# A change to a kernel

A Trainium2 kernel in raw Bass. Each change is traced through the code before it is run; then its result is given, and at the end why.

## The inputs

From the reference program:

~~~python
kernel_name = 'mk_adaln_attn_ffn_d1_seqx_r4_f1e08c'
~~~

The reference program's inputs, by name, type and shape:

~~~text
x: float32 [32, 64, 1024]
itok_B_0_15: int32 [32]
itok_B_0_7: int32 [32]
itok_B_2182_4065: int32 [32]
_lenS: int32 [32]
L0_cond_weights: float32 [16, 64, 64]
L0_attn_scales_q: float32 [8, 4096]
L0_attn_scales_k: float32 [8, 1024]
L0_attn_scales_v: float32 [8, 1024]
L0_attn_scales_o: float32 [32, 1024]
L0_attn_qw_q: int32 [1024, 4096]
L0_attn_qw_k: int32 [1024, 1024]
L0_attn_qw_v: int32 [1024, 1024]
L0_attn_qw_o: int32 [4096, 1024]
L0_cond2_W_sess: float32 [8, 64, 128]
L0_cond2_b_sess: float32 [8, 128]
L0_cond2_W2: float32 [128, 64]
L0_cond2_b2: float32 [64]
L0_ffn_W_base: float32 [1024, 1024]
L0_ffn_b_base: float32 [1024]
L0_ffn_W_router: float32 [8, 1024]
L0_ffn_A: float32 [8, 16, 1024]
L0_ffn_B: float32 [8, 1024, 16]
~~~

## The kernel

This version passes the check below. Parts that the changes do not touch are left out, as marked.

~~~python
import math
from contextlib import ExitStack
import concourse.bass as bass
from concourse import mybir
B, SEQ, H = 32, 64, 1024
TOK = B * SEQ
HD, NH, NKV = 128, 32, 8
REP = NH // NKV
HID, NEXP, RANK = 128, 8, 16
P = 128
KT = H // P
CH = 512
NC = TOK // CH
CB = CH // SEQ
CT = CH // P
NT = TOK // P
UNITS = ("k", 0, 1, "v", 2, 3)
NU, NI = 4, 2
V_AT = UNITS.index("v")
NKT = NI * KT
NADD = NI * (KT - 1)
ROPED = [u for u in UNITS if u != "v"]
WO_PIECES = 2 * REP
QKV_PIECES = 2 * NU
PIECES = WO_PIECES + QKV_PIECES
INT_PIECES = 2 * NI
YT = 2 * CT
TILES_FIRST = 4
W_BITS = 11
H_BITS = 14
QKV_DOWN = 2.0 ** -26
# ... lines 32 to 38 stand in the diff
          w_sess, b_sess, w2, b2, w_base_t, b_base, w_router_t, a_t, b_cat,
          rope_cos, rope_sin, neg_mask, ident16, ident32, row_of, t_of, tri, out):
    f32, f16, i32 = mybir.dt.float32, mybir.dt.float16, mybir.dt.int32
    ALU, ACT, X = mybir.AluOpType, mybir.ActivationFunctionType, mybir.AxisListType.X
    MAX = bass.bass_isa.ReduceOp.max
    ds = bass.ds
    ctx = ExitStack()
    with ctx:
        def sb(name, shape, dt):
            return ctx.enter_context(nc.sbuf_tensor(name, shape, dt))
        def pb(name, shape=(P, CH), dt=f32):
# ... lines 50 to 52 left out
        y = sb("y", [P, NT, H], f32)
        hid = sb("hid", [P, 2, KT, TOK], f16)
        QKV_END = 2 * KT * P * NU
        INT_END = QKV_END + KT * P * NI
        ACC_END = INT_END + 2 * CH * NI
# ... lines 58 to 65 left out
        work = sb("work", [P, 5632], f32)
        stage = work[:, 0:2048].rearrange("p (s w n) -> p s w n", s=2, w=2)
        w32 = work[:, 2048:3072].rearrange("p (s n) -> p s n", s=2)
        ra = work[:, 3072:4096].rearrange("p (s n) -> p s n", s=2)
        rb = work[:, 4096:4608]
        sm = work[:, 4608:5632].rearrange("p (h b s) -> p h b s", h=2, b=CB)
        qb = sb("qb", [P, 2, 2, CB, 2, SEQ], f16)
        kb = sb("kb", [P, 2, CH], f16)
        vb = sb("vb", [P, 2, CT, HD], f16)
        pp = sb("pp", [P, 2, CH], f16)
        pt = sb("pt", [P, 2, CT, P], f16)
        cb = sb("cb", [P, 2, REP, CH], f16)
        rmax = sb("rmax", [P, 2, CB], f32)
        rsum = sb("rsum", [P, 2, CB], f32)
        rinv = sb("rinv", [P, 2, CB], f32)
        cos_t = sb("cos_t", [P, SEQ], f32)
        sin_t = sb("sin_t", [P, SEQ], f32)
        mask_t = sb("mask_t", [P, SEQ], f32)
# ... lines 84 to 91 stand in the diff
        cidx = sb("cidx", [1, B], i32)
        sidx = sb("sidx", [1, B], i32)
        raw = hid[:, :, :, :].bitcast(f32).rearrange("p l k t -> p (l k t)")
        wc = cb[:, :, :, :].bitcast(f32).rearrange("p a h c -> p (a h c)").rearrange("p (i d) -> p i d", i=NT)
        tile_buf = [small[:, 0:CH], misc[:, 0:CH]]
        pj = [pb("pj0"), pb("pj1")]
        sa, sbk, ex = pb("sa"), pb("sbk"), pb("ex")
# ... lines 99 to 104 stand in the diff
                   stat_w stat_x stat_c2 stat_wb stat_x1 top_w top_x top_c2 top_wb top_x1
                   scal w_scales_ready h_scale_ready scales_ready
                   cond_done cond_hi cond_split
                   dq_scaled dq_hi w_ready int_in int_ready int_raw_in int_scaled kt_done kt_read added acc_read
                   proj_done proj_read rope_sum rope_hi qk_ready v_hi
                   scores_done masked rowmaxed shifted exps summed inverted probs probs_hi probs_split
                   tp_done pt_copied pv_done ctx_hi ctx_split o_done y_added wb_read
                   wsess_in masks_made wsess_masked onehot_made bias_done bias_ready c2_in small_split small_hi
# ... lines 113 to 116 left out
        S = {n: sem(n) for n in names.split()}
# ... lines 118 to 120 left out
        wb_in = [sem("wb_in0"), sem("wb_in1")]
        wf_in = [sem("wf_in0"), sem("wf_in1")]
        block = ctx.enter_context(nc.Block())
        arena = wts[:, :].bitcast(f32)
# ... lines 125 to 137 stand in the diff
        lg = vm[:, 0:128].rearrange("p (t e) -> p t e", t=NT)
        le = vm[:, 128:256].rearrange("p (t e) -> p t e", t=NT)
        rk = vm[:, 256:384].rearrange("p (t e) -> p t e", t=NT)
# ... lines 141 to 143 left out
        bb = [kb[:, :, :].bitcast(f32).rearrange("p l t -> p (l t)"),
              vb[:, :, :, :].bitcast(f32).rearrange("p l t d -> p (l t d)")]
        src_tmp = [[pp[:, :, :].bitcast(f32).rearrange("p l t -> p (l t)"),
                    pt[:, :, :, :].bitcast(f32).rearrange("p l t n -> p (l t n)")], bb]
        def xpart(c, part):
            return hid[:, part, :, CH * c:CH * (c + 1)]
        def source_dst(i, kh, part):
            return hid[:, part, 4 * kh:4 * kh + 4, P * i:P * (i + 1)]
        id32 = small[:, 0:128]
        w2_t = small[:, 128:192]
        b2_t = small[:, 192:256]
        wr_t = small[:, 256:320].rearrange("p (k e) -> p k e", k=KT)
        tri_t = small[:, 320:384]
        row_t = small[:, 384:385]
        tt_t = small[:, 385:393]
        len_t = small[:, 393:409].bitcast(i32)
        seq_t = small[:, 409:441].bitcast(i32)
        ids_t = small[0:NEXP, 441:473].bitcast(i32)
        bias_t = small[:, 473:505]
        bs_t = misc[0:NEXP, 0:128]
        hot_t = misc[0:NEXP, 128:160]
        cm_t = misc[:, 160:176]
        tm_t = misc[:, 192:448].rearrange("p (k b) -> p k b", k=KT)
        w2h = misc[:, 448:512].bitcast(f16).rearrange("p (l s) -> p l s", l=2)
        wrh = misc[:, 512:576].bitcast(f16).rearrange("p (l k e) -> p l k e", l=2, k=KT)
# ... lines 169 to 175 stand in the diff
        def roped_index(j):
            return sum(1 for u in UNITS[:j] if u != "v")
        lg_bank = tp[:, :, :, :].bitcast(f32).rearrange("p l t n -> p (l t n)")
        base_bank = [cx[0], cx[1], sa, ex]
        gate_bank = [sbk, pj[0]]
        h_bank = [[cx[0], cx[1]], [pj[0], pj[1]]]
# ... lines 182 to 188 left out
        def w_out_piece(n, part):
            half, h = n // REP, n % REP
            return w_out[:, h, part, 512 * half:512 * half + 512]
        def out_tile(t):
            return t % CT, t // CT
        def small_parts():
            return ((lambda part: w2h[:, part, :], w2_t, col(SC2 + 2)),
# ... lines 196 to 202 stand in the diff
            return range(min(NKT, TILES_FIRST + 2 * t), min(NKT, TILES_FIRST + 2 * t + 2))
        def cond_bank(n):
            return cond_banks[n % len(cond_banks)]
        def ctx_src(e):
            return cx[e][:, :].rearrange("p (m s) -> p m s", s=SEQ)
        def ctx_columns(e, j):
            return cx[e][:, :].rearrange("p (h j s) -> p j h s", h=2, s=SEQ)[:, j]
        def ctx_dst(h, e, part):
            return cb[:, part, 2 * h:2 * h + 2, :].rearrange("p h (j e s) -> p e (h j) s", e=2, s=SEQ)[:, e]
        ACT_CHUNKS = 2
        def load_cond(queue, i, odd, c):
            s = queue.value_load(cidx[0:1, ds(i * 2 + odd, 1)], min_val=0, max_val=15)
            queue.dma_start(wc[SEQ * odd:SEQ * (odd + 1), ds(i, 1), SEQ * odd:SEQ * (odd + 1)],
                            cond_w[ds(s, 1), :, :].rearrange("a c d -> c a d")).then_inc(wc_in[c], 16)
        @block.sync
        def _(sp):
# ... lines 219 to 224 left out
            sp.sem_inc(S["o_done"], YT)
            sp.sem_inc(S["y_added"], YT)
            at = [0]
            def load_stats(src, n, name, place=raw):
                sp.dma_start(place[:, at[0]:at[0] + n], src).then_inc(S[name], 16)
# ... lines 230 to 236 left out
            sp.dma_start(sidx[:, :], ids_rep[0:1, :]).then_inc(S["idx_in"], 16)
            def load_x(c):
                sp.dma_start(y[:, CT * c:CT * (c + 1), :],
                             x[CH * c:CH * (c + 1), :].rearrange("(i p) n -> p i n", p=P)).then_inc(x_in[c], 16)
            load_x(0)
            def load_piece(g, z):
                slot = z % 2
                if isinstance(g, int):
                    if PIECES * g + z >= 2:
                        sp.wait_ge(S["dq_scaled"], PIECES * g + z - 1)
                else:
                    sp.wait_ge(S["dq_scaled"], g * PIECES + (z - 1))
                if z < QKV_PIECES:
# ... lines 250 to 253 left out
                    src = qw[rows:rows + 4 * P, ds(col, HD)].rearrange("(k p) n -> p k n", p=P)
                    scale = s[4 * half:4 * half + 4, ds(col, HD)].partition_broadcast(P)
                    shape = "p (k n) -> p k n"
                    sp.dma_start(stage[:, slot, 0, :].bitcast(i32).rearrange(shape, k=4), src).then_inc(staged[slot], 16)
                    sp.dma_start(stage[:, slot, 1, :].rearrange(shape, k=4), scale).then_inc(staged[slot], 16)
                else:
                    half, h = (z - QKV_PIECES) // REP, (z - QKV_PIECES) % REP
                    src = q_o[ds(g * (REP * HD) + h * HD, HD), half * 512:half * 512 + 512]
                    scale = s_o[ds(g * REP + h, 1), half * 512:half * 512 + 512].rearrange("a n -> (a n)").partition_broadcast(P)
                    sp.dma_start(stage[:, slot, 0, :].bitcast(i32), src).then_inc(staged[slot], 16)
                    sp.dma_start(stage[:, slot, 1, :], scale).then_inc(staged[slot], 16)
            def load_int(g, p):
                rows, at = 4 * P * (p % 2), g * (REP * HD) + (REP - NI + p // 2) * HD
                if not isinstance(g, int) or p:
                    sp.wait_ge(S["int_ready"], INT_PIECES * g + p)
                sp.dma_start(int_stage[:, :].rearrange("p (k n) -> p k n", k=4),
                             q_q[rows:rows + 4 * P, ds(at, HD)].rearrange("(k p) n -> p k n", p=P)).then_inc(S["int_in"], 16)
            def load_int_scales(g):
                at = g * HD
                if not isinstance(g, int):
                    sp.wait_ge(S["int_scaled"], g * 1)
                sp.dma_start(int_raw[:, :], s_q_cols[ds(at, HD), :]).then_inc(S["int_raw_in"], 16)
            sp.wait_ge(S["idx_in"], 32)
            sp.wait_ge(S["wc_zero"], 1)
            for c in range(NC):
                with sp.Fori(CT * c, CT * (c + 1)) as i:
# ... lines 280 to 282 left out
                if c + 1 < NC:
                    load_x(c + 1)
                if c == 0:
# ... lines 286 to 296 stand in the diff
                        load_int_scales(g)
# ... lines 298 to 325 stand in the diff
                    sp.wait_ge(S["wf_split"], z - 1)
                dst = wstage[:, z % 2, :]
                if z < A_PIECES:
                    dst = dst.rearrange("p (k n) -> p k n", k=4)
                    src = a_t[CH * z:CH * (z + 1), :].rearrange("(k p) n -> p k n", p=P)
                else:
                    k, n0 = (z - A_PIECES) // 2, 512 * (z % 2)
                    src = w_base_t[P * k:P * (k + 1), n0:n0 + 512]
                sp.dma_start(dst, src).then_inc(wf_in[z % 2], 16)
                if z == 1:
                    sp.wait_ge(S["o_done"], YT + YT * NKV * NC)
                    sp.dma_start(bc_t, b_cat).then_inc(S["bcat_in"], 16)
            sp.wait_ge(S["xf_split"], 2 * NT)
            for n in range(2):
                sp.dma_start(bb[n], b_base[512 * n:512 * (n + 1)].partition_broadcast(P)).then_inc(S["bb_in"], 16)
            for t in range(NT):
                sp.wait_ge(S["result"], 2 * (t + 1))
                sp.dma_start(out[P * t:P * (t + 1), :], y[:, t, :]).then_inc(S["stored"], 16)
            sp.wait_ge(S["stored"], 16 * NT)
        FIRST_PIECES = ((0,), (), (), (2,))
        @block.gpsimd
        def _(gp):
            gp.memset(wc, 0.0).then_inc(S["wc_zero"], 1)
            def over_partitions(ready, count, lo, hi, done):
                gp.wait_ge(S[ready], count)
                gp.partition_all_reduce(top[:, lo:hi], stat[:, lo:hi], P, MAX).then_inc(S[done], 1)
# ... lines 352 to 354 left out
            with gp.Fori(0, NC * NKV) as s:
                for n in range(NKT):
# ... lines 357 to 360 left out
                    gp.wait_ge(S["kt_read"], NKT * s + (n + 1))
# ... lines 362 to 375 left out
        def _(dve):
# ... lines 377 to 381 left out
            def dequant_scale(g, z):
                slot = z % 2
                dve.wait_ge(staged[slot], 32 * (PIECES // 2) * g + 32 * (z // 2 + 1))
                if not isinstance(g, int) or PIECES * g + z >= 2:
                    dve.wait_ge(S["w_ready"], PIECES * g + (z - 1))
                dve.scalar_tensor_tensor(out=w32[:, slot, :], in0=stage[:, slot, 0, :].bitcast(i32), scalar=-8.0,
                                         in1=stage[:, slot, 1, :], op0=ALU.add, op1=ALU.mult).then_inc(S["dq_scaled"], 1)
# ... lines 389 to 392 left out
            def dequant_split(g, z):
                scale = UNIT_SCALE[UNITS[z // 2]] if z < QKV_PIECES else col(S4 + 3)
                dve.wait_ge(S["dq_hi"], PIECES * g + z + 1)
                dve.scalar_tensor_tensor(out=piece_dst(z, 1), in0=w32[:, z % 2, :], scalar=scale,
                                         in1=piece_dst(z, 0), op0=ALU.mult, op1=ALU.subtract).then_inc(S["w_ready"], 1)
# ... lines 398 to 402 left out
            def absmax(to, src, axis=X):
                return dve.tensor_reduce(to, src, axis, ALU.max, apply_absolute_value=True)
# ... lines 405 to 410 left out
            at = 0
# ... lines 412 to 415 left out
            def scale_ints(g):
                dve.wait_ge(S["int_raw_in"], 16 * g + 16)
                if not isinstance(g, int):
                    dve.wait_ge(S["kt_read"], NKT * NC * g)
                dve.tensor_scalar(int_scale[:, :], int_raw[:, :], UNIT_SCALE[0], None, ALU.mult).then_inc(S["int_scaled"], 1)
            def chunk_max(c):
                dve.wait_ge(x_in[c], 16)
                absmax(stat[:, T_X + c:T_X + c + 1], y[:, CT * c:CT * (c + 1), :].rearrange("p i n -> p (i n)")).then_inc(S["stat_x"], 1)
# ... lines 424 to 437 left out
            for c in range(NC):
                for k in range(KT):
# ... lines 440 to 443 left out
                    t = slice(CH * c, CH * (c + 1))
# ... lines 445 to 450 left out
            def score_factors():
                link(dve.tensor_scalar(col(A, NC), col(ISH, NC), 1.0 / QKV_DOWN, None, ALU.mult))
                link(dve.tensor_scalar(col(QS, NC), col(A, NC), col(IS4), None, ALU.mult))
                link(dve.tensor_scalar(col(KS, NC), col(A, NC), col(IS4 + 1), HD ** -0.5, ALU.mult, ALU.mult))
                link(dve.tensor_tensor(col(F_SCORE, NC), col(QS, NC), col(KS, NC), ALU.mult))
# ... lines 456 to 466 stand in the diff
                last.then_inc(S["stat_c2"], 1)
            def small_scales():
                dve.wait_ge(S["top_wb"], 1)
                dve.wait_ge(S["top_c2"], 2)
                dve.tensor_copy(col(M + 3), top[:, T_WB:T_WB + 1])
                link(dve.tensor_copy(col(M, 3), top[:, T_A:T_A + 3]))
                pow2(SC2, ISC2, col(M, 4), 4, 8, H_BITS).then_inc(S["scales_ready"], 1)
                dve.wait_ge(S["scales_ready"], 1)
            def small_operands():
                for n, (dst, src, scale) in enumerate(small_parts()):
                    dve.wait_ge(S["small_hi"], n + 1)
                    dve.scalar_tensor_tensor(out=dst(1), in0=src, scalar=scale, in1=dst(0), op0=ALU.mult,
                                             op1=ALU.subtract).then_inc(S["small_split"], 1)
                dve.tensor_scalar(hot_t, ids_t, row_t[0:NEXP, :], None, ALU.is_equal).then_inc(S["onehot_made"], 1)
                dve.tensor_scalar(cm_t, len_t, row_t, None, ALU.is_gt)
                dve.tensor_tensor(tm_t, seq_t.unsqueeze(1).broadcast_to([P, KT, B]), tt_t.unsqueeze(2).broadcast_to([P, KT, B]),
                                  ALU.is_gt).then_inc(S["masks_made"], 1)
            def mask_sessions():
                dve.wait_ge(S["masks_made"], 1)
                dve.wait_ge(S["wsess_in"], 16 * B)
                dve.tensor_tensor(ws, ws, cm_t.unsqueeze(2).broadcast_to([P, NT, HID]), ALU.mult).then_inc(S["wsess_masked"], 1)
            def tables(t, b):
                return t[:, :].unsqueeze(1).broadcast_to([P, b, SEQ])
# ... lines 490 to 493 left out
                return qb[:, u // 2, part, :, u % 2, :]
            def rope(p4, j):
# ... lines 496 to 502 stand in the diff
                    read, read_count = "acc_read", NI * NC * g + (NI * c + j - NU + 1)
                a = ra[:, roped_index(j) % 2, :].rearrange("p (b s) -> p b s", b=CB)
                b = rb[:, :].rearrange("p (b s) -> p b s", b=CB)
                src = bank[:, :].rearrange("p (b s) -> p b s", b=CB)
                dve.wait_ge(S[ready], count)
                if not isinstance(g, int) or m >= 2:
                    dve.wait_ge(S["qk_ready"], m - (1 if roped_index(j) else 0))
                dve.tensor_tensor(a, src, tables(cos_t, CB), ALU.mult)
                half = HD // 2
                if not isinstance(g, int) or m >= 1:
                    dve.wait_ge(S["rope_sum"], m)
                dve.tensor_tensor(b[0:half], src[half:HD], sin_t[half:HD, :].unsqueeze(1).broadcast_to([half, CB, SEQ]), ALU.mult)
                dve.tensor_tensor(b[half:HD], src[0:half], sin_t[0:half, :].unsqueeze(1).broadcast_to([half, CB, SEQ]),
                                  ALU.mult).then_inc(S[read], 1)
                dve.wait_ge(S[read], read_count)
                dve.tensor_tensor(a, a, b, ALU.add).then_inc(S["rope_sum"], 1)
            def rope_split(p4, j):
                g, c = p4
                m = 5 * NC * g + (5 * c + roped_index(j))
                a = ra[:, roped_index(j) % 2, :].rearrange("p (b s) -> p b s", b=CB)
                dve.wait_ge(S["rope_hi"], m + 1)
                dve.tensor_tensor(rope_write(j, 1), a, rope_write(j, 0), ALU.subtract).then_inc(S["qk_ready"], 1)
# ... lines 525 to 531 stand in the diff
                r = 2 * NC * g + (2 * c + h)
                dve.wait_ge(S["scores_done"], r + 1 + 2)
                dve.wait_ge(S["probs_split"], r + 1)
# ... lines 535 to 538 left out
                dve.reduce_max(rmax[:, h, :], sm[:, h, :, :], X).then_inc(S["rowmaxed"], 1)
                dve.wait_ge(S["rowmaxed"], r + 1)
                dve.tensor_tensor(sm[:, h, :, :], sm[:, h, :, :], rmax[:, h, :].unsqueeze(2).broadcast_to([P, CB, SEQ]),
                                  ALU.subtract).then_inc(S["shifted"], 1)
            def soft_norm(g, c, h):
                r = 2 * NC * g + (2 * c + h)
                dve.wait_ge(S["exps"], r + 1)
                dve.reduce_sum(rsum[:, h, :], sm[:, h, :, :], X).then_inc(S["summed"], 1)
                dve.wait_ge(S["summed"], r + 1)
                dve.reciprocal(rinv[:, h, :], rsum[:, h, :]).then_inc(S["inverted"], 1)
                dve.wait_ge(S["inverted"], r + 1)
                dve.scalar_tensor_tensor(out=sm[:, h, :, :], in0=sm[:, h, :, :], scalar=P_UP,
                                         in1=rinv[:, h, :].unsqueeze(2).broadcast_to([P, CB, SEQ]), op0=ALU.mult,
                                         op1=ALU.mult).then_inc(S["probs"], 1)
# ... lines 553 to 557 left out
            def pt_copy(g, c, h):
                r = 2 * NC * g + (2 * c + h)
                dve.wait_ge(S["tp_done"], r + 1 + 2)
                dve.wait_ge(S["pv_done"], r + 2)
                dve.tensor_copy(pt[:, :, :, :].rearrange("p l t n -> p (l t n)"),
                                tp[:, :, :, :].rearrange("p l t n -> p (l t n)")).then_inc(S["pt_copied"], 1)
# ... lines 564 to 570 left out
            def x1_max(c, t):
                dve.wait_ge(S["y_added"], YT * NC * (NKV - 1) + (YT * c + t + 1 + YT))
                i, half = out_tile(t)
                return absmax(x1max[:, YT * c + t:YT * c + t + 1], y[:, CT * c + i, 512 * half:512 * half + 512])
            def add_out(g, c, ahead, between, last=False):
                banks = early_bank if last and c == NC - 2 else out_bank
                for t in range(YT):
                    dve.wait_ge(S["o_done"], YT * NC * g + (YT * c + t + 1 + YT))
                    i, half = out_tile(t)
                    dst = y[:, CT * c + i, 512 * half:512 * half + 512]
                    dve.scalar_tensor_tensor(out=dst, in0=banks[t % len(banks)][:, :], scalar=col(F_OUT + c), in1=dst,
                                             op0=ALU.mult, op1=ALU.add).then_inc(S["y_added"], 1)
                    if last and t:
                        x1_max(c, t - 1)
                    if ahead and t in ROPE_AFTER:
                        j = NU + ROPE_AFTER.index(t)
                        rope(ahead, j)
                        rope_split(ahead, j)
                    between(t)
                if last:
                    return x1_max(c, YT - 1)
            dve.wait_ge(S["consts_in"], 64)
            ROPE_AFTER = (2, 6)
            def step(g, c, ahead, extra, between, last=False):
                if ahead or not last:
                    soft_shift(g, c, 0)
                if ahead:
                    rope(ahead, 0)
                if ahead or not last:
                    soft_norm(g, c, 0)
# ... lines 601 to 619 stand in the diff
                    extra(3)
                ctx_lo(g, c, 1)
                if last and c == NC - 2:
                    soft_shift(g, c + 1, 0)
                return add_out(g, c, ahead, between, last)
            def group(g, last=False):
                def nothing(j):
                    pass
                def wo_between(t):
                    if t < 2:
                        dequant(g, PIECES - REP + 2 * t)
# ... lines 631 to 633 left out
                def scales(j):
                    if j == 1:
                        scale_ints(g + 1)
# ... lines 637 to 654 stand in the diff
                    elif t == 6:
# ... lines 656 to 664 stand in the diff
                return end
            for j in range(NU):
                if j == V_AT:
                    v_split((0, 0))
                else:
                    rope((0, 0), j)
# ... lines 671 to 673 left out
            for j in range(NU, NU + NI):
                rope((0, 0), j)
                rope_split((0, 0), j)
            dequant(0, PIECES - REP - 2)
            score_factors()
            with dve.Fori(0, NKV - 1) as g:
                group(g)
            group(NKV - 1, last=True).then_inc(S["x1_maxed"], 1)
            dve.wait_ge(S["x1_maxed"], 1)
            dve.reduce_max(stat[:, T_X1:T_X1 + 1], x1max[:, :], X).then_inc(S["stat_x1"], 1)
# ... lines 684 to 691 left out
            dve.tensor_copy(bias_t, ex[:, 0:B]).then_inc(S["bias_ready"], 1)
            def h2_lo(i):
                for e in range(2):
                    for th in range(2):
                        dve.wait_ge(S["h2_hi"], 4 * i + 2 * e + th + 1)
                        t = slice(512 * th, 512 * th + 512)
                        dve.scalar_tensor_tensor(out=h2[i % 2][:, 1, e, t], in0=g32[:, e, t], scalar=col(SH2),
                                                 in1=h2[i % 2][:, 0, e, t], op0=ALU.mult, op1=ALU.subtract).then_inc(S["h2_split"], 1)
# ... lines 700 to 738 left out
            dve.wait_ge(S["lg_done"], NT)
# ... lines 740 to 761 left out
            dve.tensor_tensor(gates, rk.unsqueeze(3).broadcast_to([P, NT, NEXP, RANK]),
                              di.unsqueeze(2).unsqueeze(3).broadcast_to([P, NT, NEXP, RANK]), ALU.mult).then_inc(S["route_ready"], 1)
# ... lines 764 to 769 left out
            for n in range(2 * NT):
                dst = y[:, n // 2, 512 * (n % 2):512 * (n % 2) + 512]
# ... lines 772 to 775 left out
                dve.tensor_tensor(dst, dst, bb[n % 2], ALU.add).then_inc(S["result"], 1)
        @block.scalar
        def _(act):
# ... lines 779 to 782 left out
            def dequant_hi(g, z):
                scale = UNIT_SCALE[UNITS[z // 2]] if z < QKV_PIECES else col(S4 + 3)
                act.wait_ge(S["dq_scaled"], PIECES * g + z + 1)
                act.activation(piece_dst(z), w32[:, z % 2, :], ACT.Copy, scale=scale).then_inc(S["dq_hi"], 1)
            act.wait_ge(S["idx_in"], 32)
            act.wait_ge(S["wc_zero"], 1)
            for c in range(ACT_CHUNKS):
                with act.Fori(CT * c, CT * (c + 1)) as i:
                    load_cond(act, i, 1, c)
            def int_piece(g, p):
                act.wait_ge(S["int_in"], 16 * INT_PIECES * g + 16 * (p + 1))
                act.activation(w_int[:, p // 2, 4 * (p % 2):4 * (p % 2) + 4, :].rearrange("p k n -> p (k n)"), int_stage[:, :],
                               ACT.Copy, bias=-8.0).then_inc(S["int_ready"], 1)
            for c in range(NC):
                act.wait_ge(S["h_scale_ready"], c + 1)
                for k in range(KT):
                    n = c * KT + k
                    act.wait_ge(S["cond_done"], n + 1)
                    act.activation(hid[:, 0, k, CH * c:CH * (c + 1)], cond_bank(n)[:, :], ACT.Copy,
                                   scale=col(SH + c)).then_inc(S["cond_hi"], 1)
                act.wait_ge(S["w_scales_ready"], 1)
# ... lines 804 to 810 stand in the diff
                a = ra[:, roped_index(j) % 2, :].rearrange("p (b s) -> p b s", b=CB)
                u = UNITS[j]
                dst = kb[:, 0, :].rearrange("p (b s) -> p b s", b=CB) if u == "k" else qb[:, u // 2, 0, :, u % 2, :]
                act.wait_ge(S["rope_sum"], m + 1)
                act.wait_ge(S["scores_done"], 2 * NC * g + 2 * c + 2)
                act.activation(dst, a, ACT.Copy).then_inc(S["rope_hi"], 1)
            def v_hi(p4):
# ... lines 818 to 824 stand in the diff
                act.activation(sm[:, h, :, :], sm[:, h, :, :], ACT.Exp).then_inc(S["exps"], 1)
            def prob_hi(g, c, h):
                r = 2 * NC * g + (2 * c + h)
                act.wait_ge(S["probs"], r + 1)
                act.wait_ge(S["tp_done"], r + 2)
                act.activation(pp[:, 0, :], sm[:, h, :, :].rearrange("p b s -> p (b s)"), ACT.Copy).then_inc(S["probs_hi"], 1)
            def ctx_hi(g, c, h):
                r = 2 * NC * g + (2 * c + h)
                act.wait_ge(S["pv_done"], r + 1 + 2)
                act.wait_ge(S["o_done"], YT * NC * g + YT * c + YT)
                for e in range(2):
                    act.activation(ctx_dst(h, e, 0), ctx_src(e), ACT.Copy, scale=1.0 / P_UP).then_inc(S["ctx_hi"], 1)
            def read_tile(p4, n):
                g, c = p4
                i, k = n // KT, n % KT
                first = isinstance(g, int) and g == c == 0
# ... lines 841 to 843 left out
                act.wait_ge(S["kt_done"], NKT * NC * g + (NKT * c + n + 1))
                if k == 0:
                    dst = acc[:, i, :]
                    if not first:
                        act.wait_ge(S["acc_read"], NI * NC * g + (NI * c + i - 1))
                else:
                    dst = tile_buf[a % 2]
                    if not first or a >= 2:
                        act.wait_ge(S["added"], NADD * NC * g + (NADD * c + a - 1))
                act.activation(dst, tile_bank(n, first)[:, :], ACT.Copy, scale=int_scale[:, n:n + 1]).then_inc(S["kt_read"], 1)
            def step(g, c, ahead, extra, tail, last=False):
# ... lines 855 to 858 left out
                if ahead:
                    rope_hi(ahead, 0)
                    extra(0)
                prob_hi(g, c, 1)
# ... lines 863 to 871 stand in the diff
                if last and c == NC - 2:
                    exps(g, c + 1, 0)
                for t in range(YT):
                    if ahead:
                        for n in tiles_at(t):
                            read_tile(ahead, n)
                        if t - 1 in (2, 6):
                            rope_hi(ahead, NU + (2, 6).index(t - 1))
                    if t:
                        tail(t - 1)
                tail(YT - 1)
            def group(g, last=False):
                def nothing(j=0):
# ... lines 885 to 888 left out
                def wo_tail(t):
                    if t == 0:
                        act.wait_ge(S["o_done"], YT * NC * g + YT)
                    if t < 2:
                        pair(g, PIECES - REP + 2 * t)
                def next_int(p):
                    act.wait_ge(S["kt_done"], NKT * NC * g + (NKT * (NC - 1) + KT * (p // 2 + 1)))
                    int_piece(g + 1, p)
                def nxt_tail(t):
                    if t in (0, 1, 4, 5):
                        j = (0, 1, 4, 5).index(t)
                        act.wait_ge(S["proj_done"], NU * NC * g + (NU * (NC - 1) + j + 1))
# ... lines 901 to 905 left out
                def wo_next(t):
                    if t in (4, 5):
                        act.wait_ge(S["o_done"], YT * NC * g + (YT * (NC - 1) + YT + CT))
                        pair(g + 1, QKV_PIECES + 2 * (t - 4))
                def small_tail(t):
                    if t == YT - 1:
                        act.wait_ge(S["scales_ready"], 1)
                        for dst, src, scale in small_parts():
                            act.activation(dst(0), src, ACT.Copy, scale=scale).then_inc(S["small_hi"], 1)
                for c in range(NC):
                    ahead = (g, c + 1) if c + 1 < NC else (None if last else (g + 1, 0))
                    if last:
                        step(g, c, ahead, nothing, (wo_tail, nothing, nothing, small_tail)[c], last)
                    else:
                        step(g, c, ahead, ints if c == 3 else nothing, (wo_tail, nothing, nxt_tail, wo_next)[c])
            for j in range(NU):
                if j == V_AT:
                    v_hi((0, 0))
                else:
                    rope_hi((0, 0), j)
# ... lines 926 to 931 stand in the diff
                rope_hi((0, 0), j)
            for z in (PIECES - REP - 2, PIECES - REP - 1):
                dequant_hi(0, z)
            with act.Fori(0, NKV - 1) as g:
                group(g)
            group(NKV - 1, last=True)
            act.wait_ge(S["bias_ready"], 1)
            act.wait_ge(S["h2_scale_ready"], 1)
            def wf_hi(z):
                act.wait_ge(wf_in[z % 2], 16 * (z // 2 + 1))
                act.activation(wf_dst(z, 0), wstage[:, z % 2, :], ACT.Copy, scale=wf_scale(z)).then_inc(S["wf_hi"], 1)
            def source_hi(i):
                for kh in range(2):
                    act.wait_ge(S["src_ready"], 2 * i + kh + 1)
                    act.activation(source_dst(i, kh, 0), src_tmp[i % 2][kh].rearrange("p (k t) -> p k t", k=4),
                                   ACT.Copy).then_inc(S["xf_hi"], 1)
            def copy_lora(c):
                act.wait_ge(S["lora_done"], CT * (c + 1))
                act.activation(hw[:, CH * c:CH * (c + 1)], ex[:, :], ACT.Copy).then_inc(S["lora_copied"], 1)
            for i in range(NT):
# ... lines 952 to 960 left out
                for n, (e, th) in enumerate(tiles):
                    act.wait_ge(S["gelu_done"], 4 * i + n + 1)
                    act.activation(h2[i % 2][:, 0, e, 512 * th:512 * th + 512], g32[:, e, 512 * th:512 * th + 512],
                                   ACT.Copy, scale=col(SH2)).then_inc(S["h2_hi"], 1)
# ... lines 965 to 978 left out
        def _(pe):
# ... lines 980 to 990 left out
                    last.then_inc(S["cond_done"], 1)
            PARTS = ((0, 0), (0, 1), (1, 0))
            def project(p4, j):
# ... lines 994 to 1004 stand in the diff
                            for lw, lh in PARTS:
                                last = mm(bank[:, P * i:P * (i + 1)], hid[:, lw, k, CH * c + P * i:CH * c + P * (i + 1)],
                                          w_qkv[:, j, lh, k, :], start=(k == 0 and (lw, lh) == (0, 0)),
                                          stop=(k == KT - 1 and (lw, lh) == (1, 0)))
                else:
                    for k in range(KT):
                        for lw, lh in PARTS:
                            last = mm(bank[:, :], w_qkv[:, j, lw, k, :], hid[:, lh, k, CH * c:CH * (c + 1)],
                                      start=(k == 0 and (lw, lh) == (0, 0)), stop=(k == KT - 1 and (lw, lh) == (1, 0)))
                last.then_inc(S["proj_done"], 1)
            def project_tile(p4, n):
                g, c = p4
                i, k = n // KT, n % KT
                first = isinstance(g, int) and g == c == 0
                if k % 4 == 0:
                    pe.wait_ge(S["int_ready"], INT_PIECES * g + (2 * i + k // 4 + 1))
# ... lines 1021 to 1027 stand in the diff
                   stop=True).then_inc(S["kt_done"], 1)
            def scores(g, c, h, early=False):
                pe.wait_ge(S["qk_ready"], 5 * NC * g + (5 * c + (3, 5)[h]))
                pe.wait_ge(S["y_added"], YT * NC * g + YT * c + (0 if early else (YT - 2, YT)[h]))
                for b in range(CB):
                    for lq, lk in PARTS:
                        last = mm(score_bank[h][:, SEQ * b:SEQ * (b + 1)], qb[:, h, lq, b, :, :].rearrange("p h s -> p (h s)"),
                                  kb[:, lk, SEQ * b:SEQ * (b + 1)], start=(lq, lk) == (0, 0), stop=(lq, lk) == (1, 0))
# ... lines 1036 to 1044 left out
            def weigh_values(g, c, h):
                r = 2 * NC * g + (2 * c + h)
                pe.wait_ge(S["proj_read"], NU * NC * g + (NU * c + V_AT + 1))
# ... lines 1048 to 1057 left out
            def project_out(g, c, ahead, early=False):
                banks = early_bank if early else out_bank
                for t in range(YT):
# ... lines 1061 to 1066 left out
                    if t % CT == 0:
                        pe.wait_ge(S["w_ready"], PIECES * g + (QKV_PIECES + REP * (1 + t // CT)))
                    if t == 1 and not early:
                        pe.wait_ge(S["masked"], 2 * NC * g + (2 * c + 2))
                    if t == 0 or t >= len(banks):
                        pe.wait_ge(S["y_added"], YT * NC * g + (YT * c + YT + (t - len(banks) + 1 if t else -1)))
# ... lines 1073 to 1105 left out
            pe.wait_ge(S["consts_in"], 64)
            pe.wait_ge(S["cond_split"], NC * KT)
            for j in range(NU):
# ... lines 1109 to 1114 stand in the diff
            pe.wait_ge(S["onehot_made"], 1)
            pe.wait_ge(S["y_added"], YT * NC * NKV + YT - 1)
            mm(ex[:, 0:B], bs_t, hot_t, start=True, stop=True).then_inc(S["bias_done"], 1)
            pe.wait_ge(S["wsess_masked"], 1)
            def hidden2(i):
                for e in range(2):
                    rows = slice(SEQ * e, SEQ * (e + 1))
                    if i == 0 and e == 1:
                        pe.wait_ge(S["y_added"], YT * NC * NKV + YT)
                    for th in range(2):
                        if i:
                            pe.wait_ge(S["gelu_done"], 4 * (i - 1) + 2 * e + th + 1)
                        mm(h_bank[e][th][:, :], ws[rows, i, :], y[rows, i, 512 * th:512 * th + 512],
                           start=True, stop=True).then_inc(S["hid_done"], 1)
            def sources(i):
                pe.wait_ge(S["h2_split"], 4 * (i + 1))
                for kh in range(2):
                    if i:
                        pe.wait_ge(S["src_biased"], 2 * (i - 1) + kh + 1)
                    for kk in range(4):
                        for e in range(2):
                            k = 4 * kh + kk
                            at = SEQ * (2 * kk + e)
# ... lines 1138 to 1188 left out
            for c in range(NC):
                if c >= 2:
                    pe.wait_ge(S["lora_ready"], c - 1)
                for i in range(CT):
                    last = mm(gate_bank[c % 2][:, P * i:P * (i + 1)], gates[:, CT * c + i, :, :].rearrange("p e r -> p (e r)"),
                              id32, start=True, stop=True)
                last.then_inc(S["wexp_done"], 1)
            for n in range(2 * NT):
                if n >= 4:
                    base(n)
                pe.wait_ge(S["lora_ready"], n // YT + 1)
# ... lines 1200 to 1245 left out
~~~

## The check

Each version is built for the chip and then run in the instruction-level simulator with its race detector on. The run must end, and the outputs must be finite and agree with the reference within bounds. A version can fail by a data race, a semaphore race, a deadlock, NaN or inf, wrong values, a read of memory that it has not written, or a refusal by the build. The simulator fills memory that was never written with NaN and refuses most reads of bytes that still belong to an earlier tile. The race detector takes semaphore waits and drains, with what follows from them, as order. Queue order serves between TensorE's matmuls and transposes, except in the row-tile case below; on another engine it does not order a compute instruction's write after an earlier compute instruction's read, whatever the distance. It also counts as data races, when nothing orders them, two engines on one PSUM bank and 32-partition quadrant, reads included; two matmuls from different row tiles of one tiling mode into one bank and quadrant; and two Pool instructions in which different Q7 cores both read or both write the same 16 partitions, the cores being counted from each operand's start partition. A wait on an engine's compute instruction covers its earlier compute instructions. Most reads of SBUF or PSUM bytes last written under another tensor's name are refused, padding included.

## Change 1, to the kernel above

~~~diff
--- before.py
+++ after.py
@@ -32,7 +32,7 @@
 P_UP = 2.0 ** 14
 TINY = 2.0 ** -100
 EXPONENT = 0x7F800000
-WB_STATS = KT
+WB_STATS = 2 * KT
 WB_PIECES = 2 * KT
 A_PIECES = 2
 def build(nc, x, cond_rep, ids_rep, seq_rep, len_rep, cond_w, s_q, s_q_cols, s_k, s_v, s_o, q_q, q_k, q_v, q_o,
@@ -84,8 +84,9 @@
         id16 = sb("id16", [P, P], f16)
         small = sb("small", [P, 512], f32)
         misc = sb("misc", [P, 640], f32)
-        stat = sb("stat", [P, 32], f32)
-        top = sb("top", [P, 32], f32)
+        stat = sb("stat", [P, 17 + WB_STATS], f32)
+        top = sb("top", [P, 17], f32)
+        wbmax = stat[:, 17:17 + WB_STATS]
         x1max = sb("x1max", [P, NC * YT], f32)
         sc = sb("sc", [P, 80], f32)
         bits = sb("bits", [P, 16], i32)
@@ -99,6 +100,7 @@
         tp = pb("tp", (P, 2, CT, P), f16)
         cx = [pb("cx0"), pb("cx1")]
         score_bank = [sbk, sa]
+        unit_bank = [pj[0], pj[1], ex, pj[0]]
         out_bank = [ex, sa, sbk]
         early_bank = [ex, cx[0], cx[1]]
         names = """consts_in idx_in stats_in stats2_in wc_zero
@@ -125,13 +127,13 @@
         wb16 = wts[:, 0:2 * KT * H].rearrange("p (l k n) -> p l k n", l=2, k=KT)
         a16 = wts[:, 2 * KT * H:2 * KT * H + 2 * KT * P].rearrange("p (l k n) -> p l k n", l=2, k=KT)
         bc_t = arena[:, 9216:10240]
-        hw = work[:, 2048:4096]
+        hw = work[:, 0:2048]
         ws = hw.rearrange("p (i d) -> p i d", i=NT)
         cb32 = cb[:, :, :, :].bitcast(f32).rearrange("p a h c -> p (a h c)")
         g32 = cb32.rearrange("p (e t) -> p e t", e=2)
         gates = cb32.rearrange("p (t e r) -> p t e r", t=NT, e=NEXP)
         big1, big2 = cb32[:, 0:1024], cb32[:, 1024:2048]
-        h2 = [work[:, 0:2048].bitcast(f16).rearrange("p (l e t) -> p l e t", l=2, e=2),
+        h2 = [work[:, 2048:4096].bitcast(f16).rearrange("p (l e t) -> p l e t", l=2, e=2),
               qb[:, :, :, :, :, :].rearrange("p a l b h s -> p (a l b h s)").rearrange("p (l e t) -> p l e t", l=2, e=2)]
         wstage = sm.rearrange("p h b s -> p h (b s)")
         vm = rb
@@ -169,7 +171,7 @@
         SH, S4, IS4, ISH, A, QS, KS, F_SCORE, AV, F_OUT, M = 0, 4, 8, 12, 16, 20, 24, 28, 32, 36, 40
         SC2, ISC2 = 44, 48
         SH2, ISH2, SX, ISX, F_SRC, F_LG, F_LORA, F_BASE, BOUND, BOUND_X = 52, 53, 54, 55, 56, 57, 58, 59, 60, 64
-        T_X, T_CW, T_S4, T_A, T_R, T_W2, T_WB, T_WS, T_BS, T_X1, T_B2, T_WBS = 0, 4, 5, 9, 10, 11, 12, 13, 14, 15, 16, 17
+        T_X, T_CW, T_S4, T_A, T_R, T_W2, T_WB, T_WS, T_BS, T_X1, T_B2 = 0, 4, 5, 9, 10, 11, 12, 13, 14, 15, 16
         def col(n, k=1):
             return sc[:, n:n + k]
         UNIT_SCALE = {u: col(S4 + {"k": 1, "v": 2}.get(u, 0)) for u in UNITS}
@@ -196,7 +198,7 @@
                     (lambda part: wrh[:, part, :, :].rearrange("p k e -> p (k e)"), small[:, 256:320], col(SC2 + 1)))
         cond_banks = [pj[0], pj[1], ex, cx[0], cx[1], sa, sbk]
         def tile_bank(n, first):
-            return (ex, cx[0])[n % 2] if first else pj[n % 2]
+            return cx[n % 2] if first else pj[1 - n % 2]
         def tiles_at(t):
             if t == 0:
                 return range(0, TILES_FIRST + 2)
@@ -286,11 +288,14 @@
                     load_piece(0, 0)
                     load_piece(0, 1)
                     load_int_scales(0)
-                load_int(0, c)
+                    load_int(0, 0)
             for dst, src in ((cos_t, rope_cos), (sin_t, rope_sin), (mask_t, neg_mask), (id16, ident16)):
                 sp.dma_start(dst[:, :], src).then_inc(S["consts_in"], 16)
+            load_int(0, 1)
             for z in range(2, PIECES):
                 load_piece(0, z)
+                if z in (5, 7):
+                    load_int(0, (z - 1) // 2)
             with sp.Fori(1, NKV) as g:
                 for z in range(PIECES):
                     if z == QKV_PIECES:
@@ -298,28 +303,27 @@
                         for p in range(INT_PIECES):
                             load_int(g, p)
                     load_piece(g, z)
-            sp.wait_ge(S["dq_scaled"], PIECES * NKV)
+            sp.wait_ge(S["w_ready"], PIECES * NKV)
             for k in range(WB_STATS):
                 if k >= 2:
                     sp.wait_ge(S["wb_read"], k - 1)
-                sp.dma_start(work[:, H * (k % 2):H * (k % 2 + 1)], w_base_t[P * k:P * (k + 1), :]).then_inc(wb_in[k % 2], 16)
-            sp.wait_ge(S["wb_read"], WB_STATS)
-            at[0] = 0
+                sp.dma_start(w32[:, k % 2, :], w_base_t[P * (k // 2):P * (k // 2 + 1), CH * (k % 2):CH * (k % 2 + 1)]).then_inc(wb_in[k % 2], 16)
+            with sp.Fori(0, NT) as i:
+                for odd in range(2):
+                    s = sp.value_load(sidx[0:1, ds(i * 2 + odd, 1)], min_val=0, max_val=7)
+                    sp.dma_start(ws[SEQ * odd:SEQ * (odd + 1), ds(i, 1), :],
+                                 w_sess[ds(s, 1), :, :].rearrange("a c d -> c a d")).then_inc(S["wsess_in"], 16)
+            sp.wait_ge(S["qk_ready"], len(ROPED) * NKV * NC)
+            for dst, src in ((b2_t, b2.partition_broadcast(P)), (w2_t, w2), (bs_t, b_sess), (ids_t, ids_rep),
+                             (len_t, len_rep), (seq_t, seq_rep), (row_t, row_of), (tt_t, t_of), (tri_t, tri),
+                             (id32, ident32), (wr_t, w_router_t.rearrange("(k p) e -> p k e", p=P))):
+                sp.dma_start(dst, src).then_inc(S["c2_in"], 16)
+            at[0] = 2048
             load_stats(a_t.rearrange("(k p) n -> p k n", p=P), 1024, "stats2_in", work)
             load_stats(w_router_t.rearrange("(k p) e -> p k e", p=P), 64, "stats2_in", work)
             load_stats(w2, 64, "stats2_in", work)
             load_stats(w_sess.rearrange("s (q c) d -> (s q) (c d)", q=16), 512, "stats2_in", work)
             load_stats(b_sess.rearrange("s (q d) -> (s q) d", q=16), 8, "stats2_in", work)
-            sp.wait_ge(S["qk_ready"], len(ROPED) * NKV * NC)
-            for dst, src in ((b2_t, b2.partition_broadcast(P)), (w2_t, w2), (bs_t, b_sess), (ids_t, ids_rep),
-                             (len_t, len_rep), (seq_t, seq_rep), (row_t, row_of), (tt_t, t_of), (tri_t, tri),
-                             (id32, ident32), (wr_t, w_router_t.rearrange("(k p) e -> p k e", p=P))):
-                sp.dma_start(dst, src).then_inc(S["c2_in"], 16)
-            with sp.Fori(0, NT) as i:
-                for odd in range(2):
-                    s = sp.value_load(sidx[0:1, ds(i * 2 + odd, 1)], min_val=0, max_val=7)
-                    sp.dma_start(ws[SEQ * odd:SEQ * (odd + 1), ds(i, 1), :],
-                                 w_sess[ds(s, 1), :, :].rearrange("a c d -> c a d")).then_inc(S["wsess_in"], 16)
             sp.wait_ge(S["probs_split"], 2 + 2 * NKV * NC)
             for z in range(WB_PIECES + A_PIECES):
                 if z >= 2:
@@ -456,11 +460,11 @@
                 link(dve.tensor_scalar(col(AV, NC), col(A, NC), col(IS4 + 2), None, ALU.mult))
                 link(dve.tensor_scalar(col(F_OUT, NC), col(AV, NC), col(IS4 + 3), None, ALU.mult))
             def small_stats():
-                dve.reduce_max(stat[:, T_WB:T_WB + 1], stat[:, T_WBS:T_WBS + WB_STATS], X).then_inc(S["stat_wb"], 1)
+                dve.reduce_max(stat[:, T_WB:T_WB + 1], wbmax, X).then_inc(S["stat_wb"], 1)
                 dve.wait_ge(S["c2_in"], 16 * 11)
                 absmax(stat[:, T_B2:T_B2 + 1], b2_t)
                 dve.wait_ge(S["stats2_in"], 80)
-                at = 0
+                at = 2048
                 for n, size in ((T_A, 1024), (T_R, 64), (T_W2, 64), (T_WS, 512), (T_BS, 8)):
                     last = absmax(stat[:, n:n + 1], work[:, at:at + size])
                     at += size
@@ -496,7 +500,7 @@
                 g, c = p4
                 m = 5 * NC * g + (5 * c + roped_index(j))
                 if j < NU:
-                    bank, ready, count = pj[j % 2], "proj_done", NU * NC * g + (NU * c + j + 1)
+                    bank, ready, count = unit_bank[j], "proj_done", NU * NC * g + (NU * c + j + 1)
                     read, read_count = "proj_read", count
                 else:
                     bank, ready, count = acc[:, j - NU, :], "added", NADD * NC * g + (NADD * c + (KT - 1) * (j - NU + 1))
@@ -525,7 +529,7 @@
             def v_split(p4):
                 g, c = p4
                 dve.wait_ge(S["v_hi"], NC * g + (c + 1))
-                dve.scalar_tensor_tensor(out=vb[:, 1, :, :].rearrange("p t d -> p (t d)"), in0=pj[V_AT % 2][:, :], scalar=QKV_DOWN,
+                dve.scalar_tensor_tensor(out=vb[:, 1, :, :].rearrange("p t d -> p (t d)"), in0=unit_bank[V_AT][:, :], scalar=QKV_DOWN,
                                          in1=vb[:, 0, :, :].rearrange("p t d -> p (t d)"), op0=ALU.mult,
                                          op1=ALU.subtract).then_inc(S["proj_read"], 1)
             def soft_shift(g, c, h):
@@ -601,19 +605,20 @@
                 prob_split(g, c, 0)
                 soft_shift(g, c, 1)
                 if ahead:
+                    extra(0)
+                pt_copy(g, c, 0)
+                soft_norm(g, c, 1)
+                if ahead:
                     rope_split(ahead, 0)
-                    extra(0)
-                soft_norm(g, c, 1)
-                pt_copy(g, c, 0)
                 prob_split(g, c, 1)
                 if ahead:
                     rope(ahead, 1)
                     rope_split(ahead, 1)
                     extra(1)
-                    rope(ahead, 2)
                 pt_copy(g, c, 1)
                 ctx_lo(g, c, 0)
                 if ahead:
+                    rope(ahead, 2)
                     rope_split(ahead, 2)
                     extra(2)
                     v_split(ahead)
@@ -637,18 +642,17 @@
                 def wo_next(t):
                     if t in (4, 5):
                         dequant(g + 1, QKV_PIECES + 2 * (t - 4))
-                def wb_stats(j):
-                    k = REP * (c - 1) + j
-                    if j < REP:
+                def wb_stats(t):
+                    for k in (2 * t, 2 * t + 1):
                         dve.wait_ge(wb_in[k % 2], 16 * (k // 2 + 1))
-                        absmax(stat[:, T_WBS + k:T_WBS + k + 1], work[:, H * (k % 2):H * (k % 2 + 1)]).then_inc(S["wb_read"], 1)
+                        absmax(wbmax[:, k:k + 1], w32[:, k % 2, :]).then_inc(S["wb_read"], 1)
                 def soft_between(t):
                     if t == 1:
                         soft_norm(g, NC - 1, 0)
                 def small_between(t):
-                    if t == 0:
+                    if t == 1:
                         small_stats()
-                    elif t == 3:
+                    elif t == 4:
                         small_scales()
                     elif t == 5:
                         small_operands()
@@ -656,9 +660,9 @@
                         mask_sessions()
                 for c in range(NC):
                     ahead = (g, c + 1) if c + 1 < NC else (None if last else (g + 1, 0))
-                    extra = wb_stats if last and c in (1, 2) else scales if not last and c == 3 else nothing
+                    extra = scales if not last and c == 3 else nothing
                     if last:
-                        between = (wo_between, nothing, soft_between, small_between)[c]
+                        between = (wo_between, wb_stats, soft_between, small_between)[c]
                     else:
                         between = (wo_between, nothing, nxt_between, wo_next)[c]
                     end = step(g, c, ahead, extra, between, last)
@@ -804,7 +808,8 @@
                 for z in FIRST_PIECES[c]:
                     dequant_hi(0, z)
                     dequant_hi(0, z + 1)
-                int_piece(0, c)
+                if c in (0, NC - 1):
+                    int_piece(0, int(c > 0))
             def rope_hi(p4, j):
                 g, c = p4
                 m = 5 * NC * g + (5 * c + roped_index(j))
@@ -818,7 +823,7 @@
                 g, c = p4
                 act.wait_ge(S["proj_done"], NU * NC * g + (NU * c + V_AT + 1))
                 act.wait_ge(S["pv_done"], 2 * NC * g + 2 * c + 2)
-                act.activation(vb[:, 0, :, :].rearrange("p t d -> p (t d)"), pj[V_AT % 2][:, :], ACT.Copy,
+                act.activation(vb[:, 0, :, :].rearrange("p t d -> p (t d)"), unit_bank[V_AT][:, :], ACT.Copy,
                                scale=QKV_DOWN).then_inc(S["v_hi"], 1)
             def exps(g, c, h):
                 act.wait_ge(S["shifted"], 2 * NC * g + (2 * c + h + 1))
@@ -863,9 +868,9 @@
                 if ahead:
                     rope_hi(ahead, 1)
                     extra(1)
-                    rope_hi(ahead, 2)
                 ctx_hi(g, c, 0)
                 if ahead:
+                    rope_hi(ahead, 2)
                     extra(2)
                     v_hi(ahead)
                 ctx_hi(g, c, 1)
@@ -926,6 +931,8 @@
                 if j < 3:
                     dequant_hi(0, 4 + 2 * j)
                     dequant_hi(0, 5 + 2 * j)
+                if j < 2:
+                    int_piece(0, 2 + j)
                 for n in range(4 * j, 4 * j + 4):
                     read_tile((0, 0), n)
             for j in range(NU, NU + NI):
@@ -994,11 +1001,14 @@
                 g, c = p4
                 n = NU * NC * g + (NU * c + j)
                 pe.wait_ge(S["w_ready"], PIECES * g + 2 * (j + 1))
-                if j >= 2:
-                    pe.wait_ge(S["proj_read"], n - 1)
+                if j == V_AT:
+                    pe.wait_ge(S["proj_read"], NU * NC * g + (NU * c + 1))
                 elif not (isinstance(g, int) and g == c == 0):
-                    pe.wait_ge(S["kt_read"], NKT * NC * g + (NKT * c + j - 1))
-                bank = pj[j % 2]
+                    if j == 2:
+                        pe.wait_ge(S["y_added"], YT * NC * g + YT * c)
+                    else:
+                        pe.wait_ge(S["kt_read"], NKT * NC * g + (NKT * c - j))
+                bank = unit_bank[j]
                 if UNITS[j] == "v":
                     for i in range(CT):
                         for k in range(KT):
@@ -1021,7 +1031,7 @@
                 if n >= 2:
                     pe.wait_ge(S["kt_read"], NKT * NC * g + (NKT * c + n - 1))
                 elif not first:
-                    pe.wait_ge(S["proj_read"], NU * NC * g + (NU * c + n + 3))
+                    pe.wait_ge(S["proj_read"], NU * NC * g + (NU * c + (2, V_AT + 1)[n]))
                 bank = tile_bank(n, first)
                 mm(bank[:, :], w_int[:, i, k, :], hid[:, 0, k, CH * c:CH * (c + 1)], start=True, stop=False)
                 mm(bank[:, :], w_int[:, i, k, :], hid[:, 1, k, CH * c:CH * (c + 1)], start=False,
@@ -1109,6 +1119,7 @@
                 project((0, 0), j)
                 for n in range(4 * j, 4 * j + 4):
                     project_tile((0, 0), n)
+            pe.wait_ge(S["proj_read"], NU)
             with pe.Fori(0, NKV - 1) as g:
                 group(g)
             group(NKV - 1, last=True)
~~~

### Trace

1. The diff, hunk by hunk.
 - `WB_STATS` goes from 8 to 16.
 - `stat` becomes [P,33] and `top` [P,17]. `wbmax` is `stat[:,17:33]`.
 - `unit_bank = [pj0, pj1, ex, pj0]` is new.
 - `hw`/`ws` move to `work[:,0:2048]`, and `h2[0]` moves to `work[:,2048:4096]`.
 - `T_WBS` is dropped.
 - `tile_bank` becomes `cx[n%2]` first, otherwise `pj[1-n%2]`.
 - SP: `load_int(0,·)` moves. The w_base statistics go through `w32` halves, `ws` loads come earlier, and the small statistics go to `work[:,2048:]`.
 - DVE: statistics offset, unit banks, step order, and `wb_stats` becomes a between-callback at c=1.
 - ACT: `int_piece` placement, unit bank, and order of `rope_hi(2)`.
 - PE: project waits, tile waits, and a wait for `proj_read` ≥ NU before the loop.

2. Sizes. `stat` grows by one column and `top` shrinks by 15, so space does not matter. `over_partitions` reads `stat[:,lo:hi]` into `top[:,lo:hi]`. The named columns end at T_B2=16, inside 17. The gpsimd calls are left out; `wbmax` is reduced on DVE into T_WB, so `top` needs no columns above 16.

3. Integer pieces at the start. SP issues `load_int(0,0)` at c==0 with no wait. `load_int(0,1)` waits `int_ready` ≥ 1, and pieces 2 and 3 are loaded after z=5 and z=7, waiting for 2 and 3. ACT runs `int_piece(0,0)` at c=0 and `int_piece(0,1)` at c=3. It then runs pieces 2 and 3 at j=0 and j=1, after dequant_hi of z=4,5 and z=6,7. Could SP block? Load 2 waits `int_ready` ≥ 2, from ACT at c=3, which needs only load 1 and the conditioning stage. The pieces z=4 and 5 need `dq_scaled` ≥ 3 and 4, which DVE gives in its prologue. Load 3 follows z=7 and needs piece 2, which ACT converts at j=0 after dequant_hi(5), loaded before. PE reads `int_ready` 3 at n=8, that is after project(j=2); ACT has done piece 2 at j=0 before read_tile(0..3). No cycle appears.
 z=6 and 7 need `dq_scaled` 5 and 6: DVE lines 671-673 are unprinted, but their order is unchanged.

4. Prologue banks. For (0,0), project j=0 to pj0, 1 to pj1, 2 to ex, 3 to pj0. Tiles now use cx0/cx1, clear of ex. V_AT=3, so j=3 waits `proj_read` ≥ 1, covering unit 0's read of pj0. `proj_read` is raised by the second DVE half multiply. Its first read of `src` for `a` precedes it on DVE, and a wait on an engine's compute instruction covers its earlier compute ones. Unit 3 is V: v_hi reads pj0 on ACT, then v_split on DVE after `v_hi`, and raises `proj_read` to 4. The conditioning use of ex, pj and cx ended before `cond_split`, which PE awaits.
 The new `proj_read ≥ NU` wait before the loop covers ex (unit 2) before any step's use of ex in project_out.

5. Steady state, projecting (g,c) with c≥1, during step c-1. The unit order in PE's step is left out. `project(ahead,0)` writes pj0 with `kt_read ≥ NKT*c - 0`: all 16 tiles of the former chunk are read. Tile n=15 is odd, so it uses pj[0]; n=14 uses pj[1]. Thus j=0 into pj0 needs tile 15 read (count NKT*c), and j=1 into pj1 needs tile 14 read (count NKT*c-1). Both match the formula `NKT*c - j`.
 j=2 into ex waits `y_added ≥ YT*NC*g + YT*c`. `y_added` has an initial bias YT from SP, so project_out of chunk c-1 completes at YT*c+YT. The value YT*c, with the chunk named c being the ahead one, means chunk c-2's additions are complete. So ex is free of chunk c-2's output tiles, and chunk c-1's project_out comes later on PE. For c=0 of group g+1 the same holds across groups.
 Is ex then read before project_out of c-1 overwrites it at t=0? That wait reads `y_added ≥ YT*c+YT-1` with c now the current one, which covers earlier outputs only. ex must also be read by rope(ahead,2). DVE runs `rope(ahead,2)` before `add_out`. PE lines 1061-1066 are left out. Another chain is needed: project_out needs the context split of h=0 and h=1; `ctx_lo(g,c,1)` comes on DVE after rope(ahead,2), since rope(2) stands between ctx_lo 0 and v_split. If project_out's first matmul waits `ctx_split` for both halves, the second ctx_lo follows rope(ahead,2) on DVE. If it starts with h=0 only, ctx_lo(g,c,0) precedes rope(ahead,2).

6. Question: can project_out's t=0 begin on ex after only ctx_lo 0? The accumulation runs over h 0..3 and ctx_dst maps half h to heads 2h, 2h+1. The waits could be split by head. PE program order matters too: v is projected before weigh_values(…,1) or after; `proj_read` for V is NU*c + V_AT + 1. In the steady state project_tile n=0 into pj[1] waits `proj_read` NU*c+2 (unit 1 read), and n=1 into pj[0] waits V_AT+1=4 (v_split done, covering rope 2). tiles_at(0) gives tiles 0..5 at t==0, and ACT reads them at t=0. The PE placement of tiles within project_out's loop is left out; if the tiles of t=0 come before the output matmul, tile 1's wait on `proj_read` 4 covers ex directly. The printed lines do not show a hole here; they leave it to unseen lines.

7. Project j=3 into pj0 awaits `proj_read ≥ NU*c+1`, unit 0's read. That is right. n=0 uses pj1 after unit 1: count 2 right. For n ≥ 2, `kt_read ≥ n-1` covers tile n-2 on the same bank.

8. Step order against deadlock. DVE: soft_shift 1, extra, pt_copy 0, soft_norm 1, rope_split 0, prob_split 1, rope 1. pt_copy 0 needs `tp_done` for h=0, which needs probs_split 0, already issued. soft_norm 1 needs exps 1 on ACT, which depends on shifted 1. ACT's rope_hi(0) needs `scores_done` for both halves and precedes prob_hi 1; rope_sum 0 came at the top. DVE rope_split 0 waits rope_hi 0. ACT's order then is rope_hi 1, ctx_hi 0, rope_hi 2, matched by DVE rope 1, split 1, pt_copy 1, ctx_lo 0, rope 2. ctx_hi 0 needs `pv_done` for h=0, after pt_copy 0. rope(2) needs PE's project 2. Its ex wait is satisfied by earlier add_out. rope's `qk_ready` wait for j=2, roped index 2, is m-1, given by split 1. No cycle in printed lines.

9. Tail statistics. SP waits `w_ready ≥ PIECES*NKV`, so the final dequant_split has read w32, before loading w32 (work 2048:3072). The last dequant of the last group runs in `wo_between` at c=0 (t<2); wb_stats runs at c=1, t=0..7 with k=2t, 2t+1: 16 halves, each waiting `wb_in` 16*(k//2+1). SP reloads slot k after `wb_read ≥ k-1`. Right. ACT's read of w32 is covered by `dq_hi`, which dequant_split waited.
 `ws` at work 0:2048 is stage: its last DVE read is dequant_scale, covered by the same wait. SP's earlier DMA there is also done. wsess_in stays 16*B.
 Small statistics at work[2048:3720], w32 and ra: SP has waited `qk_ready` final, covering rope's use of ra, but is `wb_read ≥ 16` waited before overwriting w32? The explicit wait was removed. Halves 14 and 15 are read by wb_stats at c=1, t=7, inside add_out, after `ROPE_AFTER` t=6's rope_split for chunk 2. `qk_ready` final is raised in chunk c=2's step for ahead chunk 3 at t=6, later on DVE than c=1's wb_stats. So DVE order with a covering wait closes it. rb starts at 4096; the region stops at 3720.

10. `small_stats` at c=3, t==1: reads T_WB from wbmax, written long before on the same engine; many instructions intervene and semaphore waits cover them. The stats2 DMA needs `qk_ready` final, before c=3. small_scales at t=4, operands 5; ACT's small_tail comes at t=7 and waits `scales_ready`. small_scales waits `top_c2 ≥ 2`, from gpsimd. small_operands needs small_hi at t=5, while ACT's small_tail follows its tail(6) with no wait on DVE's t=6.
 c2_in loads target small/misc = tile_buf, free after the last `added`, covered by qk_ready through rope's added wait.

11. h2[0] at work 2048:4096: w32, ra. Small statistics are read by DVE before stat_c2, and h2_hi's writes by ACT follow `h2_scale_ready`. hw (0:2048) is written by copy_lora, each chunk once the ws tiles under it are dead, as before: both aliases moved together. Sources of `ws` under name `work` stay the same tensor.
 In the last group, c=NC-2 uses `early_bank` [ex, cx0, cx1] for chunk 3 in project_out, with early scores; ex holds unit 2 of chunk 3 until rope 2. `step` there runs soft_shift(g,3,0) after ctx_lo 1 and rope(ahead,2) before ctx_lo 1, so rope 2 is done before ctx_split final.

12. Forecast: the riskiest new access is unit 2 in ex against project_out's t=0, held by ctx_lo(g,c,1) standing after rope(ahead,2) on DVE, provided the out matmul needs both halves, as its sum over heads does. Every other moved wait matches its bank. A clean run is expected, with a race on ex the main residual.

Verdict before the run: it passes the check (chance of passing: 70 in 100).

### Result

The version passed the check.

## Why change 1 passed

A near version failed with a data race:

~~~text
PsumBankConflict: PSUM bank conflict (core 0): PE WRITE(pj0) and the earlier DVE READ(pj0) both use PSUM bank 0, partitions 0-31, and nothing orders them: the earlier instruction is DVE instruction #103 and engine PE is only synchronized with DVE instructions through #100.
[cut]
~~~

From that version to this one:

~~~diff
--- before.py
+++ after.py
@@ -1120,4 +1120,5 @@
                 for n in range(4 * j, 4 * j + 4):
                     project_tile((0, 0), n)
+            pe.wait_ge(S["proj_read"], NU)
             with pe.Fori(0, NKV - 1) as g:
                 group(g)
~~~

V_AT is 3, so `unit_bank` now puts V in `pj0`, the bank that the next chunk's unit 0 writes. In the steady state `project` guards that write with `kt_read` ≥ `NKT * NC * g + (NKT * c - j)`. Tile 15 lies in `pj[1 - n % 2]`, which is `pj0`, and tile 1 had already waited for `proj_read` up to `V_AT + 1`.

The first chunk breaks this chain. Its tiles are in `cx[n % 2]`, and `elif not first` skips the `proj_read` wait. For chunk (0,1), `kt_read` ≥ 16 therefore says that ACT has read the `cx` banks and finished its earlier work, the read of `pj0` in `v_hi` included, but it does not cover `v_split`. `v_split` on DVE may still be reading `pj0`.

The added `pe.wait_ge(S["proj_read"], NU)` asks for 4, the increment on `v_split`, and so orders that read before any PE write in the loop. Without it, the near version reported PE WRITE(pj0) against DVE READ(pj0), with PE synchronized only through #100 and the read at #103. The read is likely `v_split` and the write likely `project` of (0,1), unit 0: the message as printed names neither function.

The deciding rule, two engines on one PSUM bank and quadrant with nothing ordering them, comes from the message. The Trainium skill (PSUM — Partial Sum Buffer) agrees that such a collision is a hardware error on the chip.

The trace in hindsight. The forecast was right, but the wait that decides was credited to the wrong bank. Step 4 says it "covers ex (unit 2)"; it does, yet the near run shows that `pj0`, holding V, is what goes unprotected without it.

Step 5 is false for chunk (0,1): "j=0 into pj0 needs tile 15 read". The preceding tiles 0 to 15 of chunk (0,0) were in `cx0` and `cx1`, so `kt_read` ≥ 16 says nothing about DVE's read of `pj0`. For the same reason step 12's "Every other moved wait matches its bank" fails for that chunk.

Two smaller slips change no outcome. In step 3, ACT's `int_piece(0, 1)` at c=3 does not need "only load 1 and the conditioning stage": `dequant_hi` of pieces 2 and 3 stands before it, and SP loads those pieces before load 2. In step 8, the `qk_ready` count m-1 for j=2 is "given by split 1" in the trace, but split 0 already reaches it.

Step 11 is false in "for chunk 3 in project_out": `early_bank` is chosen at `c == NC - 2`, so it serves chunk 2's output.

Step 6 rested on left-out lines of `project_out`. The pass settles its doubt about `ex` for the simulator only.

To carry over. When a change moves units to other PSUM banks and the first trip uses different banks from the steady state, check each reused bank's first loop write separately, because a count that covers the old reader in later trips may cover a different bank's reader in the first.
